# A change to a kernel

A Trainium2 kernel in raw Bass. Each change is traced through the code before it is run; then its result is given, and at the end why.

## The inputs

From the reference program:

~~~python
kernel_name = 'mk_conv_attn_hybrid_d4_conv_nhwc256_r2_5c16b1'
~~~

The reference program's inputs, by name, type and shape:

~~~text
x: float32 [1, 32, 32, 128]
L0_conv_qkv_w: float32 [384, 128]
L0_conv_qkv_b: float32 [384]
L0_conv_proj_w: float32 [128, 128]
L0_conv_proj_b: float32 [128]
L0_conv_rpb: float32 [8, 13, 13]
L1_conv_wq_proj: float32 [128, 128]
L1_conv_bq_proj: float32 [128]
L1_conv_wk_proj: float32 [128, 128]
L1_conv_bk_proj: float32 [128]
L1_conv_wv_proj: float32 [128, 128]
L1_conv_bv_proj: float32 [128]
L1_conv_wq_a: float32 [128, 128]
L1_conv_bq_a: float32 [128]
L1_conv_wk_a: float32 [128, 128]
L1_conv_bk_a: float32 [128]
L1_conv_wv_a: float32 [128, 128]
L1_conv_bv_a: float32 [128]
L1_conv_wo_a: float32 [128, 128]
L1_conv_bo_a: float32 [128]
L1_conv_conv_w: float32 [5, 5, 128, 128]
L1_conv_conv_b: float32 [128]
L1_conv_ln1_g: float32 [128]
L1_conv_ln1_b: float32 [128]
L1_conv_ln2_g: float32 [128]
L1_conv_ln2_b: float32 [128]
L2_attn_Wqkv: float32 [128, 384]
L2_attn_Wproj: float32 [128, 128]
L2_attn_bproj: float32 [128]
L2_ffn_Wr: float32 [128, 8]
L2_ffn_br: float32 [8]
L2_ffn_ln_g: float32 [8, 128]
L2_ffn_ln_b: float32 [8, 128]
L2_ffn_W1: float32 [8, 128, 512]
L2_ffn_b1: float32 [8, 512]
L2_ffn_W2: float32 [8, 512, 128]
L2_ffn_b2: float32 [8, 128]
L3_attn_W_q: float32 [128, 64]
L3_attn_W_k: float32 [128, 64]
L3_attn_W_v: float32 [128, 64]
L3_attn_W_o: float32 [64, 128]
L3_attn_b_o: float32 [128]
L3_ffn_gate_w: float32 [128, 8]
L3_ffn_gate_b: float32 [8]
L3_ffn_w1: float32 [8, 128, 512]
L3_ffn_b1: float32 [8, 512]
L3_ffn_w2: float32 [8, 512, 128]
L3_ffn_b2: float32 [8, 128]
~~~

## The kernel

This version passes the check below. Parts that the changes do not touch are left out, as marked.

~~~python
from contextlib import ExitStack
import concourse.bass as bass
from concourse import mybir
P = 128
IMG = 32
T = IMG * IMG // P
N = T * P
HALF = 512
F32 = mybir.dt.float32
F32R = mybir.dt.float32r
U32 = mybir.dt.uint32
U8 = mybir.dt.uint8
# ... lines 13 to 28 left out
K_COPIES, Q_COPIES = 4, 3
# ... lines 30 to 40 left out
E = 8
FH = 512
FC = FH // P
# ... lines 44 to 54 left out
for _name, _cols in (("n0_q_b", 4), ("n0_k_b", 4), ("n1_q_b", 4), ("n1_k_b", 4), ("L0_conv_proj_b", 1), ("L0_conv_qkv_b", 3),
                     ("L1_conv_bq_proj", 1), ("L1_conv_bk_proj", 1), ("L1_conv_bv_proj", 1),
                     ("L1_conv_conv_b", 1), ("L2_ffn_ln_g", E), ("L2_ffn_ln_b", E), ("L2_ffn_b1", E * FC),
                     ("L3_ffn_b1", E * FC), ("L3_ffn_b2", E)):
    VEC[_name] = (sum(c for _, c in VEC.values()), _cols)
NVEC = sum(c for _, c in VEC.values())
ROWVEC = ["L0_conv_v_b", "L1_conv_bv_a", "L1_conv_bo_a", "L1_conv_ln1_g", "L1_conv_ln1_b", "L1_conv_ln2_g",
          "L1_conv_ln2_b", "L2_attn_bproj", "L3_attn_b_o"]
NROW = len(ROWVEC) * P + 2 * E
# ... lines 64 to 75 stand in the diff
    "pool_made": [("kvpad_zero", 1), ("kv_high", 1), ("xb2_ready", 2),
                  ("xb3_ready", 2)],
    "stack_ps": [("n0_st_ps", 16), ("n1_st_ps", 16)],
    "stack_rounded": [("n0_xh", 16), ("n1_xh", 16)],
    "stacked": [("n0_st", 16), ("n1_st", 16)],
# ... lines 81 to 93 left out
    "turned_output": [("n0_oT", T), ("n1_oT", T), ("n2_oT", T), ("n3_oT", 4)],
    "projected_ps": [("n0_proj", T), ("n1_proj", T), ("n2_proj", T), ("n3_proj", T)],
    "residual_added": [("n0_add", T), ("n1_add", T), ("n2_add", T), ("n3_add", T)],
}
for _kind, _count in (("lg_ps", 2), ("lg", 1), ("ex", 1)):
# ... lines 99 to 105 stand in the diff
KINDS["attention_T"] = [("na_T", 2), ("nc_T", 2)]
PLACE = {name: (kind, sum(c for _, c in names[:i])) for kind, names in KINDS.items() for i, (name, _) in enumerate(names)}
class Chain:
    def __init__(self, eng, sem):
        self.eng, self.sem, self.n = eng, sem, 0
# ... lines 111 to 114 left out
def build(nc, A, out):
    with ExitStack() as ctx:
# ... lines 117 to 119 left out
        def sb(name, shape, dt=F32):
            return ctx.enter_context(nc.sbuf_tensor(name, shape, dt))
        sems = {}
        def S(name):
            name = PLACE.get(name, (name, 0))[0]
            if name not in sems:
                sems[name] = ctx.enter_context(nc.semaphore(name))
            return sems[name]
        def at(name, k):
            return S(name), PLACE.get(name, (name, 0))[1] + k
        ps = ctx.enter_context(nc.psum_tensor("ps", [P, 8, HALF], F32))
# ... lines 131 to 166 left out
        cT = sb("cT", [P, N])
# ... lines 168 to 179 left out
        bK = tabs[:, 2 * N:3 * N].rearrange("p (t c) -> p t c", t=T)
        cK = tabs[:, 3 * N:4 * N].rearrange("p (t c) -> p t c", t=T)
# ... lines 182 to 184 left out
        nT = sb("nT", [P, N])
# ... lines 186 to 188 left out
        bT = sb("bT", [P, N])
# ... lines 190 to 192 left out
        oT = sb("oT", [P, N])
        aK = sb("aK", [P, T, P])
# ... lines 195 to 217 left out
        pS = arena[:, 0:4 * HALF].rearrange("p (a k) -> p a k", a=4)
        pT = sb("pT", [P, 8, HALF])
# ... lines 220 to 223 left out
        mv = sb("mv", [P, 3, T, 2])
# ... lines 225 to 229 left out
        ve = sb("ve", [P, 3, T])
        rstd = sb("rstd", [P, 3, T])
# ... lines 232 to 235 left out
        lg = sb("lg", [P, T, E])
        lm = sb("lm", [P, T])
        ex = sb("ex", [P, T, E])
        rank = sb("rank", [P, T, E])
# ... lines 240 to 245 stand in the diff
        lmask = sb("lmask", [P, T], U8)
        nanm = sb("nanm", [P, T, P], U8)
# ... lines 248 to 253 stand in the diff
        places = cflat[:, 0:SLOTS]
        placecol = cflat[:, SLOTS:SLOTS + SC]
        placeoff = cflat[:, SLOTS + SC:SLOTS + SC + E]
        w3qk = cflat[:, 25 * P - 4 * U:25 * P].rearrange("p (a r u) -> p a r u", a=2, r=2)
# ... lines 258 to 261 left out
        slotrow = bT
# ... lines 263 to 266 left out
        def hid3(e):
            k = 2 * SLOTS + FC * CAP * (e % 2)
            return arena[:, k:k + FC * CAP].rearrange("p (c n) -> p c n", c=FC)
        def hot(t):
            return krf[:, SLOTS * (t % 2):SLOTS * (t % 2) + SLOTS]
        def hotT(i):
            i %= 6
            return qrf[:, HALF * i:HALF * i + HALF] if i < 4 else krf[:, 2 * SLOTS + HALF * (i - 4):2 * SLOTS + HALF * (i - 3)]
        out_v = out.rearrange("a (t r) w c -> (r w) (a t) c", t=T)
        def row(name):
            k = ROWVEC.index(name) * P
            return rows[:, k:k + P]
        def col(name, i=0):
            k = VEC[name][0] + i
            return vcols[:, k:k + 1]
        def halves(t):
            return t[:, 0:HALF], t[:, HALF:N]
# ... lines 284 to 302 left out
        def hid(e):
            return arena[:, 4096 * (e % 2):4096 * (e % 2) + 4096].rearrange("p (c n) -> p c n", c=FC)
# ... lines 305 to 311 left out
        def _(sp):
# ... lines 313 to 326 left out
            for e in range(E):
                sp.wait_ge(*at("m2_w_high", e + 1))
                sp.wait_ge(*at("m2_w_low", e + 1))
# ... lines 330 to 332 left out
            for i in range(2):
                sp.wait_ge(*at(f"y_ready_{i}", 1))
                sp.dma_start(out_v[:, 4 * i:4 * i + 4, :], aK[:, 4 * i:4 * i + 4, :]).then_inc(S("y_out"), 16)
            sp.wait_ge(*at("y_out", 2 * 16))
        @block.gpsimd
        def _(pool):
# ... lines 339 to 357 left out
            def root(name, i, src, dst, n):
                pool.wait_ge(*at(f"{name}_var", i + 1))
                pool.tensor_tensor(dst, src, nhalf[:, 0:n], ALU.pow).then_inc(S(f"{name}_root"), 1)
                pool.wait_ge(*at(f"{name}_root", i + 1))
            def token_root(name, i):
                k = NORMS.index(name) % 3
                root(name, i, ve[:, k, 4 * i:4 * i + 4], rstd[:, k, 4 * i:4 * i + 4], 4)
            def token_roots(name):
                token_root(name, 0)
                token_root(name, 1)
# ... lines 368 to 423 left out
            def split_stacks(name):
                for t in range(T):
# ... lines 426 to 433 left out
                    dst, mask = (qr[:, t % 2], mask2) if name == "n0" else (q1[t % Q_COPIES], mask2n)
                    pool.tensor_tensor(dst.rearrange("p (g a) n -> p g a n", a=2),
                                       qst[:, :, P * t:P * t + P].unsqueeze(2).broadcast_to([P, 4, 2, P]),
                                       mask[:, :].unsqueeze(1).unsqueeze(3).broadcast_to([P, 4, 2, P]),
                                       ALU.mult).then_inc(S(f"{name}_qm"), 1)
                    pool.wait_ge(*at(f"{name}_qm", t + 1))
                    if name == "n1":
# ... lines 441 to 445 left out
                        for j in range(KV):
                            r = pool.value_load(topi[t:t + 1, j:j + 1], min_val=0, max_val=T - 1)
                            pool.tensor_tensor(vfil[:, t % 2, j:j + 1, :], vaug[:, bass.ds(r, 1), :],
                                               ones[:, 0:1].unsqueeze(2).broadcast_to([P, 1, VW]),
                                               ALU.mult).then_inc(S("v_gathered"), 1)
# ... lines 451 to 456 left out
            def split_heads(name, src, mask, nh, scores, tiles=T):
                for t in range(tiles):
# ... lines 459 to 464 left out
                    pool.tensor_tensor(qm[:, t % 2, 0:nh, :],
                                       src[:, P * t:P * t + P].unsqueeze(1).broadcast_to([P, nh, P]),
                                       mask[:, :].unsqueeze(2).broadcast_to([P, nh, P]),
                                       ALU.mult).then_inc(S(f"{name}_qm"), 1)
                    pool.wait_ge(*at(f"{name}_qm", t + 1))
            small_consts()
            pool.tensor_scalar(bv_wide, ones[:, :], col("L1_conv_bv_proj"), 0.0, ALU.mult, ALU.add).then_inc(S("bv_wide"), 1)
            pool.wait_ge(*at("bv_wide", 1))
            pool.tensor_tensor(b_kv[:, :], col("L1_conv_bk_proj"), col("L1_conv_bv_proj"), ALU.add).then_inc(S("kv_fold"), 1)
# ... lines 474 to 481 left out
            pool.tensor_tensor(convw_low[:, :, :], convw[:, :, :], convw_high[:, :, :].bitcast(F32),
                               ALU.subtract).then_inc(S("conv_w_low"), 1)
# ... lines 484 to 491 left out
            for a in range(2):
                pool.tensor_scalar(lowbias[:, 1, a, :], b_fold[:, a, :], islow[:, 2 * a:2 * a + 1], 0.0,
                                   ALU.mult, ALU.add).then_inc(S("low_bias"), 1)
# ... lines 495 to 508 left out
            pool.tensor_tensor(kv_low, kvpad.rearrange("p r w -> p (r w)"), kv_high[:, :].bitcast(F32),
                               ALU.subtract).then_inc(S("kv_low"), 1)
            pool.wait_ge(*at("kv_low", 1))
            split_stacks("n1")
            token_root("ln2", 0)
# ... lines 514 to 516 left out
            token_root("na", 0)
            add_bias(0)
            for name in ("ln1", "ln2", "na"):
                token_root(name, 1)
            split_heads("n2", aT, mask4, NH4, "n2_s")
            def w_high(e):
                if e == 0:
                    pool.wait_ge(*at("fw_in", 32))
                if e >= 2:
                    pool.wait_ge(*at("m2_fc1", 8 * (e - 1)))
# ... lines 527 to 542 stand in the diff
                return pool.iota(dst, pattern, base=0, channel_multiplier=mult, allow_small_or_imprecise_dtypes=True)
            count(places, [[1, SLOTS]], 0).then_inc(S("places_ready"), 1)
            count(placecol, [[P, SC]], 1).then_inc(S("places_ready"), 1)
            count(placeoff, [[CAP, E]], 0).then_inc(S("places_ready"), 1)
            copy(onesr[:, :], ones[:, :]).then_inc(S("places_ready"), 1)
# ... lines 548 to 554 left out
            token_roots("nc")
            for t in range(0, T, 4):
                v = aK[:, t:t + 4, :]
                pool.wait_ge(*at("nc_norm", t + 4))
                link(pool.tensor_tensor(v, v, row("L3_attn_b_o").unsqueeze(1).broadcast_to([P, 4, P]), ALU.add))
                pool.tensor_tensor(v, v, bK[:, t:t + 4, :], ALU.add).then_inc(S("xb3_ready"), 1)
            for i in range(2):
                pool.wait_ge(*at("n3_k", i + 1))
                copy(halves(k_high)[i][0:U], halves(k_stack)[i][0:U].bitcast(F32)).then_inc(S("n3_k_high"), 1)
                pool.wait_ge(*at("n3_k_high", i + 1))
            token_roots("nd")
            pool.wait_ge(*at("nd_norm", T))
            pool.wait_ge(*at("x_high", 1))
            pool.tensor_tensor(xpart[:, 1, :, :], bK[:, :, :], xpart[:, 0, :, :].bitcast(F32), ALU.subtract).then_inc(S("x_low"), 1)
            pool.wait_ge(*at("m3_slot", 1))
            pool.tensor_tensor(slotd, ident[:, :].unsqueeze(1).broadcast_to([P, T, P]),
                               slot[:, :].unsqueeze(2).broadcast_to([P, T, P]), ALU.mult).then_inc(S("slot_diagonal"), 1)
            pool.wait_ge(*at("y_clean", 1))
            pool.tensor_tensor(aK[:, 0:4, :], aK[:, 0:4, :], cK[:, 0:4, :], ALU.add).then_inc(S("y_ready_0"), 1)
        @block.scalar
        def _(act):
            def evac2(dst, banks, ready, done, bias=None):
                for i in range(2):
                    act.wait_ge(*at(ready, i + 1))
                    if bias is None:
                        ins = act.activation(halves(dst)[i], ps[:, banks[i], :], ACT.Copy)
                    else:
                        ins = act.activation(halves(dst)[i], ps[:, banks[i], :], ACT.Identity, bias=bias)
                    ins.then_inc(S(done), 1)
            def turned_half(dst, bank, ready, done, i, rows=P):
                act.wait_ge(*at(ready, i + 1))
                act.activation(halves(dst)[i][0:rows], ps[0:rows, bank + i, :], ACT.Copy).then_inc(S(done), 1)
            def padded_image(i):
# ... lines 588 to 590 left out
                act.activation(kvpad[:, 2 + 16 * i:18 + 16 * i, 2:2 + IMG], ps[:, 6 + i, :].rearrange("p (r w) -> p r w", w=IMG),
                               ACT.Identity, bias=b_kv[:, :]).then_inc(S("kvpad_ready"), 1)
            def stack_highs(name, layer):
                for u in range(16):
# ... lines 595 to 598 left out
                    low = a + layer * a
                    act.activation(pT[:, u % 4, :].bitcast(F32R), ps[:, STACK_BANKS[name][u % 4], :], ACT.Identity,
                                   bias=lowbias[:, layer, a, k:k + 1], scale=islow[:, low:low + 1]).then_inc(S(f"{name}_xh"), 1)
# ... lines 602 to 607 left out
            def evac_pT(name, m, w):
# ... lines 609 to 611 left out
                act.activation(pT[:, m % 8, 0:w], ps[:, 4 + m % 2, 0:w], ACT.Copy).then_inc(S(f"{name}_pta"), 1)
            def o_copy(name, t, bank, rows=P):
                act.wait_ge(*at(f"{name}_ot", t + 1))
                act.activation(oT[0:rows, P * t:P * t + P], ps[0:rows, bank, 0:P], ACT.Copy).then_inc(S(f"{name}_oT"), 1)
            def output_steps(name, s):
                t, r = divmod(s - O_COPY, NH8)
                if r == 0 and 0 <= t < T:
                    act.wait_ge(*at(f"{name}_pv", 2 * t + 2))
                    act.activation(vsb[:, :, :], ps[:, 6 + t % 2, 0:2 * P].rearrange("p (a n) -> p a n", a=2),
                                   ACT.Copy).then_inc(S(f"{name}_vc"), 1)
# ... lines 622 to 625 left out
            for i in range(3):
# ... lines 627 to 629 left out
                act.activation(d, ps[:, i, 0:w].rearrange("p (t h d) -> p t h d", h=NH8, d=HD8), ACT.Copy).then_inc(S("n0_v"), 1)
            def folded(step):
                act.wait_ge(*at("fold_ps", step + 1))
                if step == 0:
                    act.activation(w_turned, ps[:, 3, 0:3 * P].rearrange("p (a c) -> p a c", a=3), ACT.Copy).then_inc(S("fold_turned"), 1)
                    act.activation(b_turned[:, :, :], ps[:, 3, 3 * P:3 * P + 8].rearrange("p (a k) -> p a k", a=2),
                                   ACT.Copy).then_inc(S("fold_turned"), 1)
                else:
                    act.activation(w_fold, ps[:, 3, :].rearrange("p (a c) -> p a c", a=4), ACT.Copy).then_inc(S("fold_made"), 1)
            for s in range(HEADS + N0_V + 17):
                n = s - N0_EXP
                if 0 <= n < HEADS:
# ... lines 642 to 644 left out
                    act.activation(v, v, ACT.Exp, bias=nmx[:, t, h:h + 1], scale=-1.0).then_inc(S("n0_p"), 1)
# ... lines 646 to 653 left out
            def conv_out(i):
                act.wait_ge(*at("conv_ps", i + 1))
                act.activation(halves(eT)[i], ps[:, 3, :], ACT.Identity, bias=col("L1_conv_conv_b")).then_inc(S("gT_ready"), 1)
            def maxima_rows(f):
                act.wait_ge(*at("n1_mr", f + 1))
                dst = q1[f // 2 % Q_COPIES][Q3:Q3 + 4, 4 * (f % 2):4 * (f % 2) + 4, :].rearrange("p (g a) n -> p g a n", a=2)
                for a in range(2):
                    act.activation(dst[:, :, a, :], ps[Q3:Q3 + 4, 2, 0:P].unsqueeze(1).broadcast_to([4, 2, P]), ACT.Copy,
                                   scale=parity[Q3:Q3 + 4, a:a + 1]).then_inc(S("n1_row"), 1)
            for s in range(HEADS + N1_V + 17):
# ... lines 664 to 672 left out
                if s in CONV_COPY:
                    conv_out(CONV_COPY.index(s))
                output_steps("n1", s - N1_V)
            for i in range(2):
                turned_half(nT, 0, "na_tps", "na_T", i)
                turned_half(bT, 4, "n2_k_ps", "n2_k", i)
            for s in range(T + 6):
                if s < T:
                    for h in range(NH4):
                        act.wait_ge(*at("n2_sr", NH4 * s + h + 1))
                        v = pS[:, s % 4, P * h:P * h + P]
                        act.activation(v, v, ACT.Exp, bias=nmx[:, s, h:h + 1], scale=-1.0).then_inc(S("n2_p"), 1)
# ... lines 685 to 688 left out
                if 0 <= t < T:
# ... lines 690 to 692 left out
                    act.activation(pT[:, t % 4, :], ps[:, 2 + t % 2, :], ACT.Copy).then_inc(S("n2_pta"), 1)
            def router_exp(pre):
                act.wait_ge(*at(f"{pre}_lg", 1))
                act.activation(ex[:, :, :], lg[:, :, :], ACT.Exp).then_inc(S(f"{pre}_ex"), 1)
            def expert_layer(pre, func):
# ... lines 698 to 706 stand in the diff
                act.preload_act_table(func)
                for e in range(E):
                    if 1 <= e < E - 1:
                        x_high(e + 1)
                    for c in range(2 * FC):
# ... lines 712 to 726 stand in the diff
                turned_half(nT, 0, "nc_tps", "nc_T", i)
            for i in range(2):
                act.wait_ge(*at("n3_q_ps", i + 1))
                act.activation(halves(q_high)[i], ps[:, 2 + i, :], ACT.Copy, scale=U ** -0.5).then_inc(S("n3_q_high"), 1)
                act.wait_ge(*at("n3_k_ps", i + 1))
                act.activation(halves(k_masked)[i], ps[:, 4 + i, :], ACT.Copy, scale=neglo[:, 0:1]).then_inc(S("n3_k_masked"), 1)
            def maxima_row(i):
                act.wait_ge(*at("n3_row_ps", i + 1))
                act.activation(halves(q_low)[i][U:U + 1], ps[0:1, 7, :], ACT.Copy).then_inc(S("n3_row"), 1)
            def turned_sums(u):
                act.wait_ge(*at("n3_pv", T * (u // 2 + 1)))
                act.activation(oT[0:U + 1, 2 * P * u:2 * P * u + 2 * P], ps[0:U + 1, 6 + u // 2, 2 * P * (u % 2):2 * P * (u % 2) + 2 * P],
                               ACT.Copy).then_inc(S("n3_oT"), 1)
# ... lines 740 to 752 left out
            evac2(nT, (0, 1), "nd_tps", "nd_T")
            act.activation(xpart[:, 0, :, :], bK[:, :, :], ACT.Copy).then_inc(S("x_high"), 1)
            router_exp("m3")
            act.wait_ge(*at("m3_gathered", T))
            for c in (0, 2):
                w = min(HALF, SLOTS - HALF * c)
                act.activation(xg[:, HALF * c:HALF * c + w], ps[:, c, 0:w], ACT.Copy).then_inc(S("m3_xg_act"), 1)
                if c == 0:
                    act.wait_ge(*at("slotrow_ps", 1))
                    act.activation(slotrow[:, :].rearrange("p (a n) -> p a n", a=2), ps[:, 6:8, :],
                                   ACT.Copy).then_inc(S("slotrow"), 1)
            def turned_high(g):
                act.wait_ge(*at("m3_turned_ps", g + 1))
                k0, k1 = TURNS[g]
                act.activation(ypart[:, 0, k0:k1, :], ps[:, 1 + g % 2, 0:P * (k1 - k0)].rearrange("p (k c) -> p k c", c=P),
                               ACT.Copy).then_inc(S("m3_high"), 1)
            for e in range(E):
                for c in range(FC):
# ... lines 771 to 773 left out
                    act.activation(hid3(e)[:, c, :], ps[:, 3 + 2 * (e % 2) + c // 2, CAP * (c % 2):CAP * (c % 2) + CAP],
                                   ACT.Relu, bias=col("L3_ffn_b1", FC * e + c)).then_inc(S("m3_h"), 1)
# ... lines 776 to 780 left out
            for i in range(2):
                act.wait_ge(*at("m3_combined", 15 + 5 * i))
                act.activation(halves(cT)[i], ps[:, 3 + i, :], ACT.Copy).then_inc(S("m3_outT"), 1)
        @block.tensor
        def _(pe):
            def mm(dst, lhsT, rhs, start=True, stop=True):
                return pe.matmul(dst, lhsT, rhs, start=start, stop=stop, skip_group_check=True)
            def warm(n, bank):
                for _ in range(n):
                    mm(ps[:, bank, 0:2 * P], w0[:, 0, :], first[:, 0:2 * P])
            def turn4(bank, srcs, cols=P, rows=P):
                for j, src in enumerate(srcs):
                    ins = pe.transpose(ps[0:rows, bank, cols * j:cols * j + cols], src, ident[0:cols, 0:cols])
                return ins
            def product(ready, banks, w, src, rows=P):
                for i in range(2):
                    mm(ps[0:rows, banks[i], :], w, halves(src)[i]).then_inc(S(ready), 1)
# ... lines 798 to 802 left out
            def tokens_to_channels(ready, banks, src, norm):
                for i in range(2):
                    pe.wait_ge(*at(norm, 4 * i + 4))
                    turn4(banks[i], [src[:, 4 * i + j, :] for j in range(4)]).then_inc(S(ready), 1)
            def group_average(i, bank):
# ... lines 808 to 810 left out
                mm(ps[:, bank, 0:2], gavg[:, :], ge[:, :]).then_inc(S("gn_avg"), 1)
# ... lines 812 to 828 left out
            mm(ps[:, 3, 8:9], w0[:, 3, :], col("L0_conv_qkv_b", 2)).then_inc(S("bias_through"), 1)
# ... lines 830 to 1043 left out
            def channels_half(norm, i):
                pe.wait_ge(*at(f"{norm}_norm", 4 * i + 4))
                turn4(i, [bK[:, 4 * i + j, :] for j in range(4)]).then_inc(S(f"{norm}_tps"), 1)
# ... lines 1047 to 1054 left out
            for i in range(2):
                channels_half("na", i)
                pe.wait_ge(*at("na_T", i + 1))
                mm(ps[:, 2 + i, :], w2a[:, 0:P], halves(nT)[i]).then_inc(S("n2_q_ps"), 1)
                mm(ps[:, 4 + i, :], w2a[:, P:2 * P], halves(nT)[i]).then_inc(S("n2_k_ps"), 1)
# ... lines 1060 to 1063 left out
            for s in range(T + 6):
                if s < T:
# ... lines 1066 to 1068 left out
                    for h in range(NH4):
                        mm(ps[:, s % 2, P * h:P * h + P], qm[:, s % 2, h, :],
                           bT[:, P * s:P * s + P]).then_inc(S("n2_s"), 1)
# ... lines 1072 to 1078 left out
                if 0 <= t < T:
# ... lines 1080 to 1082 left out
                    turn4(2 + t % 2, [pS[:, t % 4, P * h:P * h + P] for h in range(NH4)]).then_inc(S("n2_pt"), 1)
# ... lines 1084 to 1092 left out
                if 0 <= t < T:
# ... lines 1094 to 1096 left out
                    mm(ps[:, 7, 0:P], oT[:, P * t:P * t + P], w2p[:, :]).then_inc(S("n2_proj"), 1)
            def router(pre, k, bank, src, ready, tiles):
                for t in tiles:
                    if t % 4 == 0:
                        pe.wait_ge(*at(ready, t // 4 + 1))
                    ins = mm(ps[:, bank, E * t:E * t + E], src[:, P * t:P * t + P], rout[:, k, :])
                    if t % 4 == 3:
                        ins.then_inc(S(f"{pre}_lg_ps"), 1)
            def experts(pre, x_ready, w_ready):
                def fc2(e):
                    w_ready(e, 1)
                    for t in range(T):
                        bank = 4 + 2 * (e % 2) + t // 4
                        if t % 4 == 0:
                            if e < 2:
                                pe.wait_ge(*at(f"{pre}_b2", 2))
                            else:
                                pe.wait_ge(*at(f"{pre}_acc", T * (e - 2) + t + 4))
                            pe.wait_ge(*at(f"{pre}_h", 2 * FC * (e + 1)))
                        for c in range(FC):
                            ins = mm(ps[:, bank, P * (t % 4):P * (t % 4) + P], hid(e)[:, c, P * t:P * t + P],
                                     fw2[:, e, c, :], start=c == 0, stop=c == FC - 1)
                        if t % 4 == 3:
                            ins.then_inc(S(f"{pre}_fc2"), 1)
                def second_biases():
                    pe.wait_ge(*at("fb2_in", 16))
                    for i in range(2):
                        pe.wait_ge(*at(f"{pre}_cwT", i + 1))
# ... lines 1125 to 1127 left out
                        ins.then_inc(S(f"{pre}_b2_ps"), 1)
                for e in range(E):
                    x_ready(e)
                    w_ready(e, 0)
                    for c in range(2 * FC):
                        g = 2 * FC * e + c
                        if g == 2 * FC + 4:
# ... lines 1135 to 1143 stand in the diff
                        for i in range(2):
                            for j in range(4):
                                ins = pe.transpose(ps[0:E, 4 + i, P * j:P * j + P], cw[:, 4 * i + j, :], ident[:, :])
                            ins.then_inc(S(f"{pre}_cwt_ps"), 1)
# ... lines 1148 to 1164 stand in the diff
            warm(7, 3)
            pe.wait_ge(*at("m2_acc", T * E))
            channels_half("nc", 0)
            warm(4, 3)
            channels_half("nc", 1)
            pe.wait_ge(*at("w3_twice", 1))
            for i in range(2):
                pe.wait_ge(*at("nc_T", i + 1))
                for a, name in enumerate(("n3_q_ps", "n3_k_ps")):
                    mm(ps[:, 2 + 2 * a + i, :], w3qk[:, a, :, :].rearrange("p r u -> p (r u)"), halves(nT)[i]).then_inc(S(name), 1)
            for i in range(2):
                values_half("n3", i, w3q[:, 2, :], U)
            def n3_scores(t):
                if t >= 2:
                    pe.wait_ge(*at("n3_nmx", t - 1))
                for i in range(2):
                    mm(ps[:, 2 * (t % 2) + i, :], q_high[:, P * t:P * t + P], halves(k_stack)[i], stop=False)
                    ins = mm(ps[:, 2 * (t % 2) + i, :], q_low[0:U, P * t:P * t + P], halves(k_stack)[i][0:U], start=False)
# ... lines 1183 to 1190 left out
            def n3_turned_scores(g):
# ... lines 1192 to 1196 left out
                mm(ps[:, 4 + g % 2, :], k_stack[:, P * j:P * j + P], halves(q_high)[i], stop=False)
                mm(ps[:, 4 + g % 2, :], k_high[0:U + 1, P * j:P * j + P], halves(q_low)[i][0:U + 1],
# ... lines 1199 to 1203 left out
            def n3_project(t):
# ... lines 1205 to 1209 left out
                mm(ps[:, t % 4, 0:P + 1], oT[0:U + 1, P * t:P * t + P], w3o[:, :]).then_inc(S("n3_proj"), 1)
# ... lines 1211 to 1245 left out
            pe.wait_ge(*at("x_low", 1))
# ... lines 1247 to 1259 left out
            def m3_fc2(e):
                pe.wait_ge(*at("m3_h", FC * (e + 1)))
# ... lines 1262 to 1266 left out
            def m3_turn(g):
# ... lines 1268 to 1271 left out
                turn4(1 + g % 2, [yT[:, P * k:P * k + P] for k in range(k0, k1)]).then_inc(S("m3_turned_ps"), 1)
            def m3_out_turn(i):
                pe.wait_ge(*at("m3_outT", i + 1))
                turn4(5 + i, [halves(cT)[i][:, P * j:P * j + P] for j in range(4)]).then_inc(S("m3_out_ps"), 1)
# ... lines 1276 to 1289 left out
            for e in range(E):
# ... lines 1291 to 1298 left out
                if e >= 2:
                    pe.wait_ge(*at("m3_h", FC * (e - 1)))
# ... lines 1301 to 1317 left out
        def _(dve):
            link = Chain(dve, S("dve_chain"))
            def group_norm(i, bank, norm):
                if i == 0:
                    for k in range(2):
                        link(dve.bn_stats(st[:, 0, k, :], halves(xT)[k]))
                    link(dve.bn_aggr(mv[:, 0, 0, :], st[:, 0, 0:2, :]))
                else:
                    dve.wait_ge(*at("g1_st", T))
                    link(dve.bn_aggr(mv[:, 0, 0, :], st[:, 0, :, :]))
                link(dve.tensor_copy(ge[:, 0:1], mv[:, 0, 0, 0:1]))
                dve.scalar_tensor_tensor(ge[:, 1:2], mv[:, 0, 0, 0:1], mv[:, 0, 0, 0:1], mv[:, 0, 0, 1:2],
                                         ALU.mult, ALU.add).then_inc(S("gn_stats"), 1)
                dve.wait_ge(*at("gn_avg", i + 1))
                dve.tensor_copy(gm[:, :], ps[:, bank, 0:2]).then_inc(S("gn_read"), 1)
                dve.wait_ge(*at("gn_read", i + 1))
                link(dve.scalar_tensor_tensor(gv[:, :], gm[:, 0:1], gm[:, 0:1], gm[:, 1:2], ALU.mult, ALU.subtract))
                dve.tensor_scalar(gv[:, :], gv[:, :], -1.0, 1e-5, ALU.mult, ALU.add).then_inc(S("g_var"), 1)
                dve.wait_ge(*at("g_root", i + 1))
                for k in range(2):
                    dve.tensor_scalar(halves(nT)[k], halves(xT)[k], gm[:, 0:1], grs[:, :],
                                      ALU.subtract, ALU.mult).then_inc(S(norm), 1)
            def stats_of(name, src, t):
                dve.bn_stats(st[:, NORMS.index(name) % 3, t, :], src[:, t, :]).then_inc(S(f"{name}_norm_st"), 1)
            def mean_of(name, t):
                k = NORMS.index(name) % 3
                dve.wait_ge(*at(f"{name}_norm_st", t + 1))
# ... lines 1345 to 1350 stand in the diff
                k = NORMS.index(name) % 3
# ... lines 1352 to 1357 stand in the diff
                    stats_of(name, src, t)
                for t in range(4 * i, 4 * i + 4):
                    mean_of(name, t)
            def normalise_half(name, src, dst, i):
                for t in range(4 * i, 4 * i + 4):
                    normalise_tile(name, src, dst, t)
# ... lines 1364 to 1366 left out
            def bias_tables(part):
# ... lines 1368 to 1370 left out
                for k, (tab, l0, l1) in enumerate(((tab_i, 0, LR), (tab_t, LR - KW, LR), (tab_b, 0, KW))):
# ... lines 1372 to 1377 left out
            dve.tensor_tensor(proj_b[:, :], ps[:, 3, 8:9], col("L0_conv_proj_b"), ALU.add).then_inc(S("proj_bias"), 1)
# ... lines 1379 to 1385 left out
            def stack_lows(name):
                for v in range(16):
                    if name == "n1" and v == 5:
                        dve.wait_ge(*at("loc_ps", 1))
                        for a, bias in enumerate(("L1_conv_bq_proj", "L1_conv_bk_proj")):
                            dve.tensor_scalar(loc[:, a, :], ps[:, 5, T * a:T * a + T], 1.0 / P, col(bias),
                                              ALU.mult, ALU.add).then_inc(S("loc_ready"), 1)
# ... lines 1393 to 1395 left out
                    dst = qst if v % 2 else kr if name == "n0" else kst
                    dve.wait_ge(*at(f"{name}_xh", v + 1))
                    bias = b_fold[:, 1 - v % 2, g:g + 1] if name == "n1" else col("n0_q_b" if v % 2 else "n0_k_b", g)
                    dve.scalar_tensor_tensor(dst[:, g, HALF * i:HALF * i + HALF], ps[:, STACK_BANKS[name][v % 4], :], bias, pT[:, v % 4, :],
                                             ALU.add, ALU.subtract).then_inc(S(f"{name}_st"), 1)
# ... lines 1401 to 1420 left out
            def normalise(name, t, bank, nh, hd, step=None):
# ... lines 1422 to 1426 left out
                dve.tensor_tensor(oK[:, t % 2, 0:nh * hd].rearrange("p (h d) -> p h d", h=nh), o[:, :, 0:hd],
                                  rs[:, t % 2, 0:nh].unsqueeze(2).broadcast_to([P, nh, hd]),
                                  ALU.mult).then_inc(S(f"{name}_o"), 1)
# ... lines 1430 to 1459 left out
            dve.tensor_reduce(n_mean[:, :], nT[:, :].rearrange("p (t n) -> p t n", t=T), AX.X, ALU.add).then_inc(S("loc_sum"), 1)
            dve.wait_ge(*at("bias_fold", 1))
            stack_lows("n1")
            def residual(ready, done, banks, dst, bias, halves_of=(0, 1)):
                for i in halves_of:
                    dve.wait_ge(*at(ready, i + 1))
                    dve.tensor_tensor(dst[:, 4 * i:4 * i + 4, :], ps[:, banks[i], :].rearrange("p (t c) -> p t c", t=4),
                                      row(bias).unsqueeze(1).broadcast_to([P, 4, P]), ALU.add).then_inc(S(done), 1)
# ... lines 1468 to 1473 left out
            def gain_tile(name, src, gain, t):
                dve.wait_ge(*at(f"{name}_norm_mv", t + 1))
                dve.scalar_tensor_tensor(src[:, t, :], src[:, t, :], mv[:, NORMS.index(name) % 3, t, 0:1], row(gain),
                                         ALU.subtract, ALU.mult).then_inc(S(f"{name}_norm_gain"), 1)
            def add_tile(name, src, plus, t):
                dve.wait_ge(*at(f"{name}_root", t // 4 + 1))
                dve.wait_ge(*at(f"{name}_norm_gain", t + 1))
                dve.scalar_tensor_tensor(plus[:, t, :], src[:, t, :], rstd[:, NORMS.index(name) % 3, t:t + 1], plus[:, t, :],
                                         ALU.mult, ALU.add).then_inc(S(f"{name}_norm"), 1)
# ... lines 1483 to 1512 left out
            for s in range(HEADS + N1_V + 17):
# ... lines 1514 to 1517 left out
                if r == 0 and 0 <= t < T:
                    dve.wait_ge(*at("n1_proj", t + 1))
                    dve.tensor_tensor(bK[:, t, :], ps[:, 6 + t % 2, 0:P], bK[:, t, :], ALU.add).then_inc(S("n1_add"), 1)
# ... lines 1521 to 1541 left out
            def n2_queries(i):
                dve.wait_ge(*at("n2_q_ps", i + 1))
                dve.tensor_scalar(halves(aT)[i], ps[:, 2 + i, :], HD4 ** -0.5, None, ALU.mult).then_inc(S("n2_q"), 1)
# ... lines 1545 to 1552 left out
            for t in range(4, T):
                gain_tile("ln2", cK, "L1_conv_ln2_g", t)
            n2_queries(0)
            for t in range(4, T):
                add_tile("ln2", cK, aK, t)
            half_stats("na", aK, 1, "ln2")
            dve.wait_ge(*at("ones_cols", 3))
            n2_values(0)
            normalise_half("na", aK, bK, 1)
            n2_queries(1)
            n2_values(1)
            for s in range(T + 7):
# ... lines 1565 to 1572 left out
                if 0 <= t < T:
                    dve.wait_ge(*at("n2_add", t + 1))
                    stats_of("nb", aK, t)
# ... lines 1576 to 1580 left out
                if 0 <= t < T:
                    dve.wait_ge(*at("n2_proj", t + 1))
                    dve.wait_ge(*at("xb2_ready", t // 4 + 1))
                    dve.tensor_tensor(aK[:, t, :], ps[:, 7, 0:P], aK[:, t, :], ALU.add).then_inc(S("n2_add"), 1)
                t = s - 6
                if 0 <= t < T:
# ... lines 1587 to 1601 stand in the diff
                dve.wait_ge(*at(f"{pre}_lg", 1))
            tril = tril8[:, :, :].unsqueeze(1).broadcast_to([P, T, E, E])
            def rank_experts():
                li = lg[:, :, :].unsqueeze(3).broadcast_to([P, T, E, E])
                lj = lg[:, :, :].unsqueeze(2).broadcast_to([P, T, E, E])
                link(dve.tensor_tensor(cm2, lj, li, ALU.is_equal))
                link(dve.tensor_tensor(cm2, cm2, tril, ALU.mult))
                link(dve.tensor_tensor(cmp_, lj, li, ALU.is_gt))
                link(dve.tensor_tensor(cmp_, cmp_, cm2, ALU.add))
                link(dve.tensor_reduce(rank[:, :, :], cmp_, AX.X, ALU.add))
# ... lines 1612 to 1621 stand in the diff
                                  ALU.subtract).then_inc(S("m2_w_low"), 1)
            def accumulate(pre, acc):
                for e in range(E):
                    if e + 2 < E:
                        x_low(e + 2)
                        w_low(e + 2)
                    for t in range(T):
                        if t % 4 == 0:
                            dve.wait_ge(*at(f"{pre}_fc2", 2 * e + t // 4 + 1))
                        if e:
                            dve.wait_ge(*at(f"{pre}_acc", T * (e - 1) + t + 1))
                        dve.scalar_tensor_tensor(acc[:, t, :], ps[:, 4 + 2 * (e % 2) + t // 4, P * (t % 4):P * (t % 4) + P],
                                                 cw[:, t, e:e + 1], acc[:, t, :],
                                                 ALU.mult, ALU.add).then_inc(S(f"{pre}_acc"), 1)
                        if e == E - 1 and t % 4 == 3:
                            dve.wait_ge(*at(f"{pre}_acc", T * e + t + 1))
                            for u in range(t - 3, t + 1):
# ... lines 1639 to 1653 stand in the diff
            link(dve.tensor_reduce(sm[:, :], ex[:, :, :], AX.X, ALU.add))
            link(dve.reciprocal(rsm[:, :], sm[:, :]))
            dve.tensor_tensor(cw[:, :, :], ex[:, :, :], over_experts(rsm[:, :]), ALU.mult).then_inc(S("m2_cw"), 1)
            for i in range(2):
                dve.wait_ge(*at("m2_b2_ps", i + 1))
                v = aK[:, 4 * i:4 * i + 4, :]
                dve.tensor_tensor(v, ps[:, 6 + i, :].rearrange("p (t c) -> p t c", t=4), v, ALU.add).then_inc(S("m2_b2"), 1)
            dve.wait_ge(*at("m2_b2", 2))
            accumulate("m2", aK)
            dve.wait_ge(*at("m2_acc", T * E))
            normalise_half("nc", aK, bK, 0)
            normalise_half("nc", aK, bK, 1)
            for i in range(2):
                dve.wait_ge(*at("n3_q_high", i + 1))
                dve.scalar_tensor_tensor(halves(q_low)[i][0:U], ps[0:U, 2 + i, :], U ** -0.5,
                                         halves(q_high)[i][0:U].bitcast(F32), ALU.mult, ALU.subtract).then_inc(S("n3_q"), 1)
                dve.wait_ge(*at("n3_k_masked", i + 1))
                dve.tensor_tensor(halves(k_stack)[i], ps[:, 4 + i, :], halves(k_masked)[i].bitcast(F32),
# ... lines 1672 to 1679 left out
            for t in range(T):
                dve.wait_ge(*at("n3_proj", t + 1))
                link(dve.reciprocal(rs[:, t % 2, 0:1], ps[:, t % 4, P:P + 1]))
                dve.scalar_tensor_tensor(aK[:, t, :], ps[:, t % 4, 0:P], rs[:, t % 2, 0:1], aK[:, t, :],
                                         ALU.mult, ALU.add).then_inc(S("n3_add"), 1)
                dve.wait_ge(*at("n3_add", t + 1))
                stats_of("nd", aK, t)
# ... lines 1687 to 1694 left out
            dve.scalar_tensor_tensor(rank[:, :, :], cw[:, :, :], 1.0, kept[:, :, :], ALU.is_lt, ALU.mult).then_inc(S("m3_hot"), 1)
# ... lines 1696 to 1721 left out
            dve.tensor_copy(xg[:, HALF:2 * HALF], ps[:, 1, :]).then_inc(S("m3_xg_dve"), 1)
# ... lines 1723 to 1729 left out
            def turned_low(g):
                dve.wait_ge(*at("m3_high", g + 1))
                k0, k1 = TURNS[g]
                dve.tensor_tensor(ypart[:, 1, k0:k1, :], ps[:, 1 + g % 2, 0:P * (k1 - k0)].rearrange("p (k c) -> p k c", c=P),
                                  ypart[:, 0, k0:k1, :].bitcast(F32), ALU.subtract).then_inc(S("m3_low"), 1)
            made = 0
            for e in range(E):
# ... lines 1737 to 1740 left out
                dve.tensor_scalar(yT[:, CAP * e:CAP * e + CAP], ps[:, 0 if e % 2 else 7, 0:CAP], col("L3_ffn_b2", e), 0.5,
                                  ALU.add, ALU.mult).then_inc(S("m3_y"), 1)
# ... lines 1743 to 1811 left out
~~~

## The check

Each version is built for the chip and then run in the instruction-level simulator with its race detector on. The run must end, and the outputs must be finite and agree with the reference within bounds. A version can fail by a data race, a semaphore race, a deadlock, NaN or inf, wrong values, a read of memory that it has not written, or a refusal by the build. The simulator fills memory that was never written with NaN and refuses most reads of bytes that still belong to an earlier tile.

## Change 1, to the kernel above

~~~diff
--- before.py
+++ after.py
@@ -64,12 +64,11 @@
 PASSES = ((0, 0), (0, 1), (1, 0))
 NORMS = ["ln1", "ln2", "na", "nb", "nn", "nc", "nd"]
 KINDS = {
-    "turned_ps": [("x1t_ps", 2), ("n1t_ps", 2), ("gt_ps", 2), ("nb_tps", 2),
-                  ("nn_tps", 2), ("nd_tps", 2)],
+    "turned_ps": [("x1t_ps", 2), ("n1t_ps", 2), ("gt_ps", 2), ("nn_tps", 2), ("nd_tps", 2)],
     "product_ps": [("kv_ps", 2), ("conv_ps", 2)],
     "values_ps": [("n0_v_ps", 3), ("l1_v_ps", 2)],
     "act_copied": [("n0_v", 3), ("fold_turned", 2), ("fold_made", 1), ("kvpad_ready", 2), ("gT_ready", 2),
-                   ("nb_T", 2), ("m2_xT", 2), ("nd_T", 2)],
+                   ("m2_xT", 2), ("nd_T", 2)],
     "dve_made": [("loc_sum", 1), ("loc_ready", 2),
                  ("topi_ready", 1), ("l1_v", 2), ("x1_tok", 2), ("n1_tok", 2), ("g_tok", 2)],
     "normalised": [("g0_norm", 2), ("g1_norm", 2)],
@@ -99,7 +98,7 @@
     KINDS["expert_" + _kind] = [(f"m2_{_kind}", _count), (f"m3_{_kind}", _count)]
 for _group in (("ln1", "nb", "nc", "nd"), ("ln2", "nn")):
     for _suffix, _count in (("norm", T), ("norm_st", T), ("norm_mv", T), ("var", 2), ("root", 2)):
-        KINDS[f"{_group[0]}_{_suffix}_and_later"] = [(f"{x}_{_suffix}", _count) for x in _group]
+        KINDS[f"{_group[0]}_{_suffix}_and_later"] = [(f"{x}_{_suffix}", _count) for x in _group if (x, _suffix) != ("nb", "norm")]
 for _suffix in ("q_ps", "k_ps", "v_ps", "q", "k", "v"):
     KINDS["attention_" + _suffix] = [(f"{x}_{_suffix}", 2) for x in ("n2", "n3")]
 KINDS["attention_tps"] = [("na_tps", 2), ("nc_tps", 2)]
@@ -240,6 +239,7 @@
         cw = sb("cw", [P, T, E])
         sm = sb("sm", [P, T])
         rsm = sb("rsm", [P, T])
+        once = sb("once", [P, T])
         kept = sb("kept", [P, T, E])
         before = sb("before", [P, T, E])
         before2 = sb("before2", [P, T, E])
@@ -248,6 +248,12 @@
         fills = sb("fills", [P, 1, P])
         q_high, k_stack, q_low, k_high = (kr[:, i, :] for i in range(4))
         k_masked = qr[:, :, :, :].rearrange("p b h n -> p (b h n)")
+        def x_cuts(e, *tiles):
+            return list(zip(*map(halves, tiles))) if e == 0 else [tuple(v[:, :] for v in tiles)]
+        def x_pieces(e):
+            return e + 2
+        def cell(e, c):
+            return (c % FC, c // FC) if e == 0 else (c // 2, c % 2)
         xpart2 = kr[:, :, :].rearrange("p (b a) n -> p b a n", b=2)
         wpart2 = qr[:, :, :, :].rearrange("p b (a c) n -> p b a (c n)", a=2)
         cflat = convw[:, :, :].rearrange("p k c -> p (k c)")
@@ -527,16 +533,18 @@
                 copy(wpart2[:, e % 2, 0, :], fw1[:, e, :]).then_inc(S("m2_w_high"), 1)
             w_high(0)
             w_high(1)
-            token_roots("nb")
-            token_roots("nn")
+            for i in range(2):
+                token_root("nn", i)
+                token_root("nb", i)
             for e in range(E):
                 dst = (bT, cT)[e % 2]
-                if e == 0:
-                    pool.wait_ge(*at("m2_xT", 2))
                 if e >= 2:
-                    pool.wait_ge(*at("m2_x_low", e - 1))
-                pool.tensor_scalar(dst[:, :], nT[:, :], col("L2_ffn_ln_g", e), col("L2_ffn_ln_b", e),
-                                   ALU.mult, ALU.add).then_inc(S("m2_xe"), 1)
+                    pool.wait_ge(*at("m2_x_low", x_pieces(e - 2)))
+                for i, (v, x) in enumerate(x_cuts(e, dst, nT)):
+                    if e == 0:
+                        pool.wait_ge(*at("m2_xT", i + 1))
+                    pool.tensor_scalar(v, x, col("L2_ffn_ln_g", e), col("L2_ffn_ln_b", e),
+                                       ALU.mult, ALU.add).then_inc(S("m2_xe"), 1)
                 if 1 <= e < E - 1:
                     w_high(e + 1)
             def count(dst, pattern, mult):
@@ -698,9 +706,9 @@
                 def x_high(e):
                     if e >= 2:
                         act.wait_ge(*at("m2_fc1", 8 * (e - 1)))
-                    act.activation(xpart2[:, e % 2, 0, :], nT[:, :], ACT.Identity, bias=col("L2_ffn_ln_b", e),
-                                   scale=col("L2_ffn_ln_g", e)).then_inc(S("m2_x_high"), 1)
-                act.wait_ge(*at("m2_xT", 2))
+                    for v, x in x_cuts(e, xpart2[:, e % 2, 0, :], nT):
+                        act.activation(v, x, ACT.Identity, bias=col("L2_ffn_ln_b", e),
+                                       scale=col("L2_ffn_ln_g", e)).then_inc(S("m2_x_high"), 1)
                 x_high(0)
                 x_high(1)
                 router_exp(pre)
@@ -712,15 +720,15 @@
                         act.wait_ge(*at(f"{pre}_fc1", 2 * FC * e + c + 1))
                         if e >= 2 and c == 0:
                             act.wait_ge(*at(f"{pre}_fc2", 2 * (e - 1)))
-                        act.activation(hid(e)[:, c // 2, HALF * (c % 2):HALF * (c % 2) + HALF], ps[:, c % 4, :], func,
-                                       bias=col("L2_ffn_b1", FC * e + c // 2)
+                        k, i = cell(e, c)
+                        act.activation(hid(e)[:, k, HALF * i:HALF * i + HALF], ps[:, c % 4, :], func,
+                                       bias=col("L2_ffn_b1", FC * e + k)
                                        ).then_inc(S(f"{pre}_h"), 1)
                     if e == 0:
                         for i in range(2):
                             act.wait_ge(*at(f"{pre}_cwt_ps", i + 1))
                             act.activation(cwT[:, HALF * i:HALF * i + HALF], ps[0:E, 4 + i, :],
                                            ACT.Copy).then_inc(S(f"{pre}_cwT"), 1)
-            evac2(oT, (0, 1), "nb_tps", "nb_T")
             evac2(nT, (2, 3), "nn_tps", "m2_xT")
             expert_layer("m2", ACT.Gelu)
             for i in range(2):
@@ -1135,9 +1143,13 @@
                             second_biases()
                         if g >= 4:
                             pe.wait_ge(*at(f"{pre}_h", g - 3))
+                        n, i = cell(e, c)
+                        if e == 0 and c == FC:
+                            pe.wait_ge(*at("m2_x_high", 2))
+                            pe.wait_ge(*at("m2_x_low", 2))
                         for k, (a, b) in enumerate(PASSES):
-                            ins = mm(ps[:, c % 4, :], wpart2[:, e % 2, a, P * (c // 2):P * (c // 2) + P],
-                                     halves(xpart2[:, e % 2, b, :])[c % 2], start=k == 0, stop=k == 2)
+                            ins = mm(ps[:, c % 4, :], wpart2[:, e % 2, a, P * n:P * n + P],
+                                     halves(xpart2[:, e % 2, b, :])[i], start=k == 0, stop=k == 2)
                         ins.then_inc(S(f"{pre}_fc1"), 1)
                     if e == 0:
                         pe.wait_ge(*at(f"{pre}_cw", 1))
@@ -1148,17 +1160,18 @@
                     if e:
                         fc2(e - 1)
                 fc2(E - 1)
+            for i in range(2):
+                warm((2, 4)[i], 5)
+                pe.wait_ge(*at("nn_norm", 4 * i + 4))
+                turn4(2 + i, [cK[:, 4 * i + j, :] for j in range(4)]).then_inc(S("nn_tps"), 1)
+                router("m2", 0, 4, nT, "m2_xT", range(4 * i, 4 * i + 4))
             warm(2, 5)
-            tokens_to_channels("nb_tps", (0, 1), bK, "nb_norm")
-            router("m2", 0, 4, oT, "nb_T", range(0, 4))
-            tokens_to_channels("nn_tps", (2, 3), cK, "nn_norm")
-            router("m2", 0, 4, oT, "nb_T", range(4, T))
-            warm(2, 5)
-            pe.wait_ge(*at("m2_xT", 2))
             def m2_w(e, second):
                 pe.wait_ge(*at("fw_in", 32))
             def m2_parts(e):
-                for name in ("m2_x_high", "m2_x_low", "m2_w_high", "m2_w_low"):
+                for name in ("m2_x_high", "m2_x_low"):
+                    pe.wait_ge(*at(name, x_pieces(e) if e else 1))
+                for name in ("m2_w_high", "m2_w_low"):
                     pe.wait_ge(*at(name, e + 1))
             experts("m2", m2_parts, m2_w)
             pe.wait_ge(*at("w3_in", 16))
@@ -1345,6 +1358,9 @@
                 dve.bn_aggr(mv[:, k, t, :], st[:, k, t, :]).then_inc(S(f"{name}_norm_mv"), 1)
                 if t % 4 == 3:
                     dve.wait_ge(*at(f"{name}_norm_mv", t + 1))
+                    if name == "nb":
+                        dve.tensor_scalar(ve[:, NORMS.index("nn") % 3, t - 3:t + 1], mv[:, k, t - 3:t + 1, 1], 1.0 + 1e-5, 1e-10,
+                                          ALU.mult, ALU.add).then_inc(S("nn_var"), 1)
                     dve.tensor_scalar(ve[:, k, t - 3:t + 1], mv[:, k, t - 3:t + 1, 1], 1e-5, None,
                                       ALU.add).then_inc(S(f"{name}_var"), 1)
             def normalise_tile(name, src, dst, t):
@@ -1352,6 +1368,10 @@
                 dve.wait_ge(*at(f"{name}_root", t // 4 + 1))
                 dve.tensor_scalar(dst[:, t, :], src[:, t, :], mv[:, k, t, 0:1], rstd[:, k, t:t + 1],
                                   ALU.subtract, ALU.mult).then_inc(S(f"{name}_norm"), 1)
+            def normalise_twice(t):
+                dve.wait_ge(*at("nn_root", t // 4 + 1))
+                dve.tensor_scalar(cK[:, t, :], aK[:, t, :], mv[:, NORMS.index("nb") % 3, t, 0:1],
+                                  rstd[:, NORMS.index("nn") % 3, t:t + 1], ALU.subtract, ALU.mult).then_inc(S("nn_norm"), 1)
             def half_stats(name, src, i, before):
                 dve.wait_ge(*at(f"{before}_norm", 4 * i + 4))
                 for t in range(4 * i, 4 * i + 4):
@@ -1587,15 +1607,17 @@
                     mean_of("nb", t)
                 if s in (T + 4, T + 5):
                     for t in (2 * (s - T - 4), 2 * (s - T - 4) + 1):
-                        normalise_tile("nb", aK, bK, t)
-                if s == T + 6:
-                    half_stats("nn", bK, 0, "nb")
+                        normalise_twice(t)
             dve.wait_ge(*at("n2_add", T))
             def over_experts(v):
                 return v.unsqueeze(2).broadcast_to([P, T, E])
-            def router_logits(pre, k, bank):
+            def router_logits(pre, k, bank, factor=None):
                 dve.wait_ge(*at(f"{pre}_lg_ps", 2))
-                link(dve.tensor_tensor(lg[:, :, :], ps[:, bank, 0:T * E].rearrange("p (t e) -> p t e", e=E),
+                logits = ps[:, bank, 0:T * E].rearrange("p (t e) -> p t e", e=E)
+                if factor is not None:
+                    link(dve.tensor_tensor(lg[:, :, :], logits, over_experts(factor[:, :]), ALU.mult))
+                    logits = lg[:, :, :]
+                link(dve.tensor_tensor(lg[:, :, :], logits,
                                        rrow[:, k, :].unsqueeze(1).broadcast_to([P, T, E]), ALU.add))
                 link(dve.tensor_reduce(lm[:, :], lg[:, :, :], AX.X, ALU.max))
                 dve.tensor_tensor(lg[:, :, :], lg[:, :, :], over_experts(lm[:, :]), ALU.subtract).then_inc(S(f"{pre}_lg"), 1)
@@ -1612,10 +1634,11 @@
             def x_low(e):
                 if e >= 2:
                     dve.wait_ge(*at("m2_fc1", 8 * (e - 1)))
-                dve.wait_ge(*at("m2_xe", e + 1))
-                dve.wait_ge(*at("m2_x_high", e + 1))
-                dve.tensor_tensor(xpart2[:, e % 2, 1, :], (bT, cT)[e % 2][:, :], xpart2[:, e % 2, 0, :].bitcast(F32),
-                                  ALU.subtract).then_inc(S("m2_x_low"), 1)
+                for i, (low, x, high) in enumerate(x_cuts(e, xpart2[:, e % 2, 1, :], (bT, cT)[e % 2], xpart2[:, e % 2, 0, :])):
+                    n = x_pieces(e) if e else i + 1
+                    dve.wait_ge(*at("m2_xe", n))
+                    dve.wait_ge(*at("m2_x_high", n))
+                    dve.tensor_tensor(low, x, high.bitcast(F32), ALU.subtract).then_inc(S("m2_x_low"), 1)
             def w_low(e):
                 dve.wait_ge(*at("m2_w_high", e + 1))
                 dve.tensor_tensor(wpart2[:, e % 2, 1, :], fw1[:, e, :], wpart2[:, e % 2, 0, :].bitcast(F32),
@@ -1639,15 +1662,16 @@
                                 stats_of("nc", acc, u)
                             for u in range(t - 3, t + 1):
                                 mean_of("nc", u)
-            normalise_half("nb", aK, bK, 1)
-            half_stats("nn", bK, 1, "nb")
-            for i in range(2):
-                normalise_half("nn", bK, cK, i)
+            for t in range(4, T):
+                normalise_twice(t)
             w_low(0)
+            x_low(0)
             w_low(1)
-            x_low(0)
-            router_logits("m2", 0, 4)
             x_low(1)
+            dve.wait_ge(*at("nb_root", 2))
+            link(dve.tensor_tensor(once[:, :], ve[:, NORMS.index("nn") % 3, :], rstd[:, NORMS.index("nn") % 3, :], ALU.mult))
+            link(dve.tensor_tensor(once[:, :], once[:, :], rstd[:, NORMS.index("nb") % 3, :], ALU.mult))
+            router_logits("m2", 0, 4, once)
             rank_experts()
             dve.wait_ge(*at("m2_ex", 1))
             link(dve.scalar_tensor_tensor(ex[:, :, :], rank[:, :, :], 2.0, ex[:, :, :], ALU.is_lt, ALU.mult))
~~~

### Trace

**Step 1, inventory in diff order.**
- KINDS: `nb_tps`, `nb_T` dropped.
- Norm groups: `nb_norm` dropped.
- New SBUF `once` [P,T].
- Helpers `x_cuts`, `x_pieces`, `cell`.
- Pool: root order becomes nn,nb per half; `m2_xe` for expert 0 in two halves, each with an `m2_xT` wait.
- ACT `x_high`: halves for e=0; `act.wait_ge(*at("m2_xT", 2))` removed.
- ACT gelu: cell order for e=0; the `nb_tps` evacuation into `oT` removed.
- PE experts: cell order, mid waits at c==FC for e=0.
- PE prologue: nn transposes in banks 2,3, router on `nT` in bank 4, warm in bank 5; `m2_parts` counts.
- DVE: `nn_var` computed from nb statistics; `normalise_twice` writes `cK`.
- DVE loop: trips s=12,13 call `normalise_twice`.
- `router_logits` gets a factor.
- `x_low` in pieces.
- DVE tail: reordered, `once` computed.

**Step 2, semaphore places.** `nn_norm` sits at offset 8 behind `ln2_norm`, and receives 8 increments from `normalise_twice`. `nn_norm_st` and `nn_norm_mv` get none now, but nn is last in its group, so no later offset shifts. In the ln1 group the norm entries are ln1, nc, nd; nc moves to offset 8, and nb no longer increments. `nn_tps` sits at 6 and `m2_xT` at 3+2+1+2+2=10. Printed writers and waiters agree. Whether an omitted line still names `nb_norm` cannot be seen.

**Step 3, does one normalisation equal two?** With variance v, the first gives r=(v+e)^-0.5 and output variance v/(v+e). The combined factor is (v(1+e)+e²)^-0.5. The code uses `1.0 + 1e-5, 1e-10`, which is exactly that. Router input was the nb output, equal to nn output times rstd_nb/rstd_nn. `once` = ve_nn·rstd_nn·rstd_nb = rstd_nb/rstd_nn. The bias is added after scaling. The values agree to rounding.

**Step 4, statistics slots.** NORMS indices: nb 3%3=0, nn 4%3=1, nc 5%3=2. `ve[:,1]` last belonged to ln2, whose roots DVE waited on in `add_tile`. The nn and nb variances both follow `dve.wait_ge(*at(f"{name}_norm_mv", t + 1))`. `normalise_twice` waits `nn_root` t//4+1; at s=12, t=0,1 need root 1, produced from `nn_var` at mean t=3 (s=9). At t=7 (s=13) the second variance appears, and t=4..7 are normalised after the loop. Pool's `nn,nb,nn,nb` order meets DVE's paired increments without a cycle. `once` is read after `nb_root` 2, and its multiplies are linked.

**Step 5, PE prologue.** The old code also started with `warm(2, 5)` here, so the bank 5 write after n2 is in its old position. i=0: wait `nn_norm` 4, transposes to bank 2, router waits `m2_xT` 1 and writes bank 4 columns 0:32. i=1: warm in bank 5, wait `nn_norm` 8, transposes to bank 3, router waits `m2_xT` 2. ACT reads bank 2 while PE is not in bank 2, and bank 3 only after `nn_tps` 2. Each router product is a single start matmul, so clearing bits in bank 4 destroys no sum.

**Step 6, expert pieces.** Pieces finished after expert e number e+2: expert 0 gives 2, expert 1 gives 3, expert 7 gives 9. PE waits 1 for e=0, then 2 at c=4; for e=1 it waits 3. `cell(0,c)`: c=0..3 gives chunks 0..3 of half 0, c=4..7 gives half 1, and ACT uses the same mapping for `hid` and the bias. Bank c%4 at c=4 waits `m2_h` 1. Pool for e=2 waits `m2_x_low` x_pieces(0)=2 before overwriting `bT`. DVE `x_low(0)` waits 1 then 2. These counts close.

**Step 7, who orders ACT's reads of `nT`?** `evac2(nT, (2, 3), "nn_tps", "m2_xT")` issues on ACT: wait `nn_tps` 1, write nT[:,0:512]; wait `nn_tps` 2, write nT[:,512:1024]. `expert_layer` follows with no line between its `def` and `x_high`. `x_high(0)` has `if e >= 2` as its only wait, so none applies. Its first piece reads nT[:,0:512], its second reads nT[:,512:1024], and `x_high(1)` reads all of nT.

Half 0: PE increments `nn_tps` to 2 only after its router waited `m2_xT` 1. ACT's wait for `nn_tps` 2 therefore covers the first write; that half is ordered through PE.

Half 1: the write is the last instruction that ACT issues before `x_high(0)`. Its completion raises `m2_xT` to 2, and PE, Pool and the router wait for that value, but ACT does not. Could strict queue order cover it? The Trainium skill's Vector engine page says that a same-engine read-after-write needs a semaphore, and gives a measured ScalarE case: an accumulator output used as the next op's `scale` is read stale. Strict FIFO gives issue order, not visible data. One ACT instruction (piece 0) lies between write and first read; that page's measurement had one intervening DVE op remove the staleness on DVE, but this is no ordering edge that a race detector follows. The kernel guards own results elsewhere too: `dve.wait_ge(*at("gn_read", i + 1))`, `pool.wait_ge(*at("kv_low", 1))`, and the removed `act.wait_ge(*at("m2_xT", 2))` did this job here. The write and the read of nT[:,512:1024] are left unordered.

**Step 8, remaining reads.** `x_high(1)` has the same gap on half 1. Pool's reads of nT are guarded per half by `pool.wait_ge(*at("m2_xT", i + 1))`. `aK` is read by `normalise_twice` and later rewritten by `m2_b2`, but `m2_b2_ps` comes from PE after it waited `nn_norm` 8, so that overwrite is ordered. `cK` was last used by ln2 in the printed lines, and `half_stats("na", ...)` waited for it. Pool refills `cT` for e=1 with no new wait; no printed earlier reader of `cT` lies near.

**Step 9, weighing.** Arithmetic, counts and banks hold on the printed lines. The one fault found is the ACT read of the second half of `nT` without a wait on `m2_xT` 2; it lies in the instruction stream on every schedule. The forecast is a data race report on `nT` between the ScalarE evacuation and the second piece of `x_high(0)`, with a pass remaining possible if the detector credits same-engine order on ACT.

Verdict before the run: it fails with a data race (chance of passing: 14 in 100).

### Result

The version failed with a data race.

~~~text
RaceCondition: Single-core race (core 0)
READ(nT) without proper synchronization with prior op WRITE(nT) which is Activation instruction #320, but this READ is only synchronized with Activation instructions through #319.
Prior Instruction I-1778 : ACT Activation wait:S[turned_ps]>=8 out=[dt.float32@nT_set+512:[[1024, 128], [1, 512]]] in=[dt.float32@ps_set+1536:[[4096, 128], [1, 512]], 0, 1, 0] func=ActivationFunctionType.Copy  update:S[act_copied]++1
Current Instruction I-1780 : ACT Activation out=[dt.float32r@kr_set+512:[[4096, 128], [1, 512]]] in=[dt.float32@nT_set+512:[[1024, 128], [1, 512]], dt.float32@first_set+544:[[624, 128], [1, 1]], dt.float32@first_set+536:[[624, 128], [1, 1]], 0] func=ActivationFunctionType.Identity  update:S[m2_x_high]++1
~~~

## Trying a fix

Step 7 found this fault. Prior instruction I-1778 is the evacuation of nT[:,512:1024] ("nT_set+512"), whose completion makes `m2_xT` 2; current instruction I-1780 is the second piece of `x_high(0)`, ordered only through ACT #319, not #320. Each piece needs its own `m2_xT` wait.

~~~diff
--- before.py
+++ after.py
@@ -707,5 +707,7 @@
                     if e >= 2:
                         act.wait_ge(*at("m2_fc1", 8 * (e - 1)))
-                    for v, x in x_cuts(e, xpart2[:, e % 2, 0, :], nT):
+                    for i, (v, x) in enumerate(x_cuts(e, xpart2[:, e % 2, 0, :], nT)):
+                        if e == 0:
+                            act.wait_ge(*at("m2_xT", i + 1))
                         act.activation(v, x, ACT.Identity, bias=col("L2_ffn_ln_b", e),
                                        scale=col("L2_ffn_ln_g", e)).then_inc(S("m2_x_high"), 1)
~~~

ACT now waits for `m2_xT` 1 before the first piece and 2 before the second; `x_high(1)` and later reads of `nT` inherit both. The evacuations precede the waits, so no new deadlock appears. The second increment follows the first through PE's router and `nn_tps` 2, so the lower wait has no uncounted racing increment. The remaining risk is a later fault in expert buffers or left-out lines that this stop hid; the printed counts make a pass likely. Chance of passing: 83 in 100.

The patched version passed the check.

The pass confirms the cause for the check; the patched version was not run on a chip. The patch cures the fault and keeps every part of the change except the removal of ACT's wait for `m2_xT` 2. "Each piece needs its own `m2_xT` wait" is false: half 0 was already ordered through PE, so only the wait for 2 supplies missing order. The wait for 1 is redundant. No other printed place needs mending.

## Why change 1 failed

The deciding rule is the race detector's: a read must be synchronised with the earlier write, even on one engine. The Trainium skill's VectorE page agrees that a same-engine read-after-write needs a semaphore. Before the change, the deleted `act.wait_ge(*at("m2_xT", 2))` protected these reads. Whether a chip would read stale bytes here is not settled: one ACT instruction stands between, and the page measured one intervening op removing staleness between Vector instructions only.

The trace in hindsight. The forecast was right. Step 7 decided it: it separated half 0, ordered through PE, from half 1, and named the second piece of `x_high(0)`.

Step 2 left open whether an omitted line still names `nb_norm`. The patched version keeps that removal and passes, so in the check no line waits for increments of `nb_norm` that no longer come. It also keeps the fused normalisation, `once`, the piece counts and the root order, so steps 3, 4 and 6 hold there. Step 8's same gap in `x_high(1)` is not named by the message; the patched version closes it, because ACT reaches that read only after its wait for `m2_xT` 2.

To carry over. When a wait is deleted because a tile is now handled in halves, check for each half that a wait still orders the read after the write, even when one engine does both. The wait may be for the write's own increment, or for another engine's increment that follows the write; here the wait through PE covered only the earlier half.
